# A change to a kernel

A Trainium2 kernel in raw Bass. Each change is traced through the code before it is run; then its result is given, and at the end why.

## The inputs

From the reference program:

~~~python
kernel_name = 'mk_decoder_postln_d1_seqx_r8_88a288'
~~~

The reference program's inputs, by name, type and shape:

~~~text
x: float32 [32, 64, 128]
ctx_1024: float32 [32, 64, 128]
mask_BxS2_fk1: float32 [32, 64]
L0_attn_W_aiv: float32 [128, 3072]
L0_attn_decay_bias: float32 [1024]
L0_attn_W_mix: float32 [1024, 128]
L0_attn_b_mix: float32 [128]
L0_xattn_Wp: float32 [128, 128]
L0_xattn_bp: float32 [128]
L0_ffn_routing_W: float32 [8, 128]
L0_ffn_expert_bias: float32 [8]
L0_ffn_sW1: float32 [128, 64]
L0_ffn_sb1: float32 [64]
L0_ffn_sW2: float32 [64, 128]
L0_ffn_sb2: float32 [128]
L0_ffn_rW1: float32 [8, 128, 64]
L0_ffn_rb1: float32 [8, 64]
L0_ffn_rW2: float32 [8, 64, 128]
L0_ffn_rb2: float32 [8, 128]
~~~

## The kernel

This version passes the check below.

~~~python
import concourse.bass as bass
from concourse import mybir
from contextlib import ExitStack
def decoder_layer(nc, x, ctx_in, mask, w_aiv, decay_bias, w_mix, b_mix, wp, bp, routing_w,
                  expert_bias, s_w1, s_b1, s_w2, s_b2, r_w1, r_b1, r_w2, r_b2, out):
    F32, BF16, U32 = mybir.dt.float32, mybir.dt.bfloat16, mybir.dt.uint32
    ALU, ACT, AXX = mybir.AluOpType, mybir.ActivationFunctionType, mybir.AxisListType.X
    B, S, D = x.shape
    P = 128
    SEQ_T = P // S
    TILES = B * S // P
    TG = 4
    GROUPS = TILES // TG
    TOK = TG * P
    SEQ_G = TG * SEQ_T
    REC = w_mix.shape[0]
    CT = REC // P
    PAD = S + 1
    LEN = SEQ_G * PAD
    NH = 16
    DK = D // NH
    HH = NH // 2
    PAIRS = HH // 2
    UNITS = 2 * TG
    VC = DK + 1
    E, HID = r_b1.shape
    MT = E * HID // P
    EPS, TINY, CLAMP = 1e-5, 1e-10, 1e-4
    GSTART = 1.0 / TINY
    NEG = -1e9
    with ExitStack() as stack:
        def sb(name, shape, dt=F32):
            return stack.enter_context(nc.sbuf_tensor(name, shape, dt))
        def sem(name):
            return stack.enter_context(nc.semaphore(name))
        x_nat = sb("x_nat", [P, TILES, D])
        ctx_nat = sb("ctx_nat", [P, TILES, D])
        ctx_key = sb("ctx_key", [P, B, D])
        waiv_sb = sb("waiv_sb", [P, 3, REC])
        wmix_sb = sb("wmix_sb", [P, CT, D])
        w1_sb = sb("w1_sb", [P, (E + 1) * HID])
        w2_sb = sb("w2_sb", [P, MT + 1, D])
        b2_sb = sb("b2_sb", [E + 1, D])
        wp_nat = sb("wp_nat", [P, D])
        wpT = sb("wpT", [P, D])
        rw_nat = sb("rw_nat", [E, D])
        rwT = sb("rwT", [P, E])
        NV = CT + MT + 1 + TILES
        R_B1, R_MASK = CT, CT + MT + 1
        vec_rows = sb("vec_rows", [NV, P])
        vec = sb("vec", [P, NV])
        mask_rows = sb("mask_rows", [B, SEQ_T, S])
        mask_key = sb("mask_key", [P, B])
        mask_pair = sb("mask_pair", [SEQ_T, TILES, S])
        key_bias = sb("key_bias", [SEQ_T, TILES, S], BF16)
        row_bias = sb("row_bias", [1, 2 * D + E])
        bias_bc = sb("bias_bc", [P, 2 * D + E])
        ones_row = sb("ones_row", [1, P])
        ident = sb("ident", [P, P])
        kmask = sb("kmask", [P, HH])
        sel = sb("sel", [E + 1, MT, P])
        ind = sb("ind", [SEQ_T, P], BF16)
        iota_i = sb("iota_i", [P, TG * E], mybir.dt.int32)
        iota_f = sb("iota_f", [P, TG, E])
        restart = sb("restart", [P, LEN])
        xT = sb("xT", [P, TILES * P])
        cT = sb("cT", [P, TILES, P])
        a_buf = sb("a_buf", [P, CT, LEN])
        q_buf = sb("q_buf", [P, CT, LEN])
        h_buf = sb("h_buf", [P, CT, LEN])
        iv_buf = sb("iv_buf", [P, CT, TOK])
        r1 = sb("r1", [P, TG, D])
        x1 = sb("x1", [P, TG, D])
        x1T = sb("x1T", [P, TOK])
        kexp = [sb(f"kexp{n}", [P, HH, P]) for n in range(2)]
        v2 = [sb(f"v2{n}", [P, SEQ_T, HH, 2 * VC]) for n in range(TG)]
        prob = [sb(f"prob{n}", [P, HH * S]) for n in range(2)]
        probT = [sb(f"probT{n}", [P, HH * S]) for n in range(2)]
        smax = sb("smax", [P, 2, HH])
        mask_q = sb("mask_q", [P, TG])
        rden = sb("rden", [P, 2, NH])
        rdenm = sb("rdenm", [P, 2, NH])
        attn = sb("attn", [P, TG, D])
        attnT = sb("attnT", [P, TOK])
        r2 = sb("r2", [P, TG, D])
        x2 = sb("x2", [P, TG, D])
        x2T = sb("x2T", [P, TOK])
        lg = sb("lg", [P, TG, E])
        top = sb("top", [P, TG, 8])
        top_i = sb("top_i", [P, TG, 8], U32)
        top_f = sb("top_f", [P, TG, 8])
        rt = [sb(f"rt{n}", [P, TG, E]) for n in range(12)]
        cf = sb("cf", [P, TG, E + 1])
        cfT = sb("cfT", [E + 1, TOK])
        hs = sb("hs", [P, MT + 1, TOK])
        hw = ctx_nat[:, :, :].rearrange("p (m t) d -> p m (t d)", m=MT)
        r3 = sb("r3", [P, TG, D])
        y_out = sb("y_out", [P, TG, D])
        norm_sb = {n: (sb(f"st{n}", [P, TG, 6]), sb(f"mv{n}", [P, TG, 2]),
                       sb(f"ln{n}", [P, TG]), sb(f"rstd{n}", [P, TG])) for n in (1, 2, 3)}
        bank = [stack.enter_context(nc.psum_tensor(f"bank{n}", [P, 512], F32)) for n in range(8)]
        ZA, ZI, ZV, MIX, SC0, SC1, TR, PV = bank
        x_in = [sem(f"x_in{g}") for g in range(GROUPS)]
        ctx_in_s = [sem(f"ctx_in{g}") for g in range(GROUPS)]
        key_in = sem("key_in")
        waiv_in = [sem(f"waiv_in{n}") for n in range(4)]
        small_in = sem("small_in")
        w_in = sem("w_in")
        out_done = sem("out_done")
        ident_made = sem("ident_made")
        const_made = sem("const_made")
        pool_step = sem("pool_step")
        dve_const = sem("dve_const")
        prep_tr = sem("prep_tr")
        prep_copied = sem("prep_copied")
        xb_made = sem("xb_made")
        za_ready, zi_ready, zv_ready = sem("za_ready"), sem("zi_ready"), sem("zv_ready")
        a_made, i_made, a2_made, s_made = sem("a_made"), sem("i_made"), sem("a2_made"), sem("s_made")
        a_clamped, iv_made, g_made = sem("a_clamped"), sem("iv_made"), sem("g_made")
        sig_made, u_made, h_made = sem("sig_made"), sem("u_made"), sem("h_made")
        mix_ready = sem("mix_ready")
        res_made = {n: sem(f"res_made{n}") for n in (1, 2, 3)}
        st_made = {n: sem(f"st_made{n}") for n in (1, 2, 3)}
        mv_made = {n: sem(f"mv_made{n}") for n in (1, 2, 3)}
        dev_made = {n: sem(f"dev_made{n}") for n in (1, 2, 3)}
        rstd_made = {n: sem(f"rstd_made{n}") for n in (1, 2, 3)}
        xn_made = {n: sem(f"xn_made{n}") for n in (1, 2, 3)}
        x1T_ready, x1T_made = sem("x1T_ready"), sem("x1T_made")
        kexp_made, v2_made = sem("kexp_made"), sem("v2_made")
        score_ready, max_made, shifted = sem("score_ready"), sem("max_made"), sem("shifted")
        exp_made, pT_ready, pT_made, pv_ready = sem("exp_made"), sem("pT_ready"), sem("pT_made"), sem("pv_ready")
        rden_made, rdenm_made, attn_made = sem("rden_made"), sem("rdenm_made"), sem("attn_made")
        maskq_made = sem("maskq_made")
        attnT_ready, attnT_made, wp_ready = sem("attnT_ready"), sem("attnT_made"), sem("wp_ready")
        x2T_ready, x2T_made = sem("x2T_ready"), sem("x2T_made")
        lg_ready, lg_made = sem("lg_ready"), sem("lg_made")
        top_made, topi_made, topf_made = sem("top_made"), sem("topi_made"), sem("topf_made")
        nabs_made, expl_made, ln1p_made = sem("nabs_made"), sem("expl_made"), sem("ln1p_made")
        route_step = sem("route_step")
        sp_made, act_made, cf_made = sem("sp_made"), sem("act_made"), sem("cf_made")
        cfT_ready, cfT_made = sem("cfT_ready"), sem("cfT_made")
        cb_ready, hid_ready, silu_made, hw_made = sem("cb_ready"), sem("hid_ready"), sem("silu_made"), sem("hw_made")
        y_ready = sem("y_ready")
        w_in_act = sem("w_in_act")
        kb_made = sem("kb_made")
        pick_step = sem("pick_step")
        eps_col = sb("eps_col", [P, 1])
        PREP = ["vec", "mask", "x0", "wp", "rw", "bias"] + [f"x{g}" for g in range(1, GROUPS)] + \
               [f"c{g}" for g in range(GROUPS)]
        prep_at = lambda name: PREP.index(name) + 1
        prep_bank = lambda n: (SC0, SC1, TR, PV)[n % 4]
        PREP_BIAS, PREP_ALL = prep_at("bias"), len(PREP)
        PREP_X = [prep_at(f"x{g}") for g in range(GROUPS)]
        EARLY = prep_at("x0")
        SMALL = 12
        DVE_CONSTS = 8
        ROUTE = 5
        PICK = 6
        seqs = lambda buf, ct: buf[:, ct, :].rearrange("p (s k) -> p s k", k=PAD)[:, :, 1:PAD]
        flat = lambda ap: ap.rearrange("p t d -> p (t d)")
        toks = lambda ap: ap.rearrange("p (s k) -> p s k", k=S)
        tile = lambda ap, t: ap[:, t * P:(t + 1) * P]
        def head_start(engine, *sems):
            for s in sems:
                engine.sem_inc(s, 1)
        def groups(engine, body):
            body(0, None)
            with engine.Fori(1, GROUPS) as i:
                body(i, i - 1)
            body(None, GROUPS - 1)
        block = stack.enter_context(nc.Block())
        @block.sync
        def _(sp):
            sp.sem_inc(out_done, 16)
            tok = lambda a: a.rearrange("(t b) s d -> (b s) t d", b=SEQ_T)
            w3 = w_aiv.rearrange("d (p c) -> d p c", p=3)
            sp.dma_start(x_nat[:, 0:TG, :], tok(x)[:, 0:TG, :]).then_inc(x_in[0], 16)
            for n in range(4):
                cols = slice(n * REC // 4, (n + 1) * REC // 4)
                sp.dma_start(waiv_sb[:, :, cols], w3[:, :, cols]).then_inc(waiv_in[n], 16)
            for g in range(1, GROUPS):
                ts = slice(g * TG, (g + 1) * TG)
                sp.dma_start(x_nat[:, ts, :], tok(x)[:, ts, :]).then_inc(x_in[g], 16)
            for g in range(GROUPS):
                ts = slice(g * TG, (g + 1) * TG)
                sp.dma_start(ctx_nat[:, ts, :], tok(ctx_in)[:, ts, :]).then_inc(ctx_in_s[g], 16)
            for half in range(2):
                sp.dma_start(ctx_key[half * S:(half + 1) * S, :, :],
                             ctx_in.rearrange("b s d -> s b d")).then_inc(key_in, 16)
            sp.dma_start(w1_sb[:, 0:E * HID].rearrange("d (e h) -> d e h", e=E),
                         r_w1.rearrange("e d h -> d e h")).then_inc(w_in, 16)
            sp.dma_start(w1_sb[:, E * HID:], s_w1).then_inc(w_in, 16)
            sp.dma_start(w2_sb[:, 0:MT, :], r_w2.rearrange("(m e) h d -> (e h) m d", e=2)).then_inc(w_in, 16)
            sp.dma_start(w2_sb[0:HID, MT, :], s_w2).then_inc(w_in, 16)
            sp.dma_start(b2_sb[0:E, :], r_b2).then_inc(w_in, 16)
            sp.dma_start(b2_sb[E:E + 1, :], s_b2.rearrange("(a d) -> a d", a=1)).then_inc(w_in, 16)
            out_t = out.rearrange("(t b) s d -> (b s) t d", b=SEQ_T)
            def store(gA, gB):
                if gB is None:
                    return
                sp.wait_ge(xn_made[3], gB * TG + TG + 1)
                sp.dma_start(out_t[:, bass.ds(gB * TG, TG), :], y_out[:, :, :]).then_inc(out_done, 16)
            with sp.Fori(0, GROUPS) as g:
                store(None, g)
            sp.wait_ge(out_done, 16 * GROUPS + 16)
        @block.gpsimd
        def _(pool):
            head_start(pool, v2_made)
            steps = [0]
            def step(ins):
                steps[0] += 1
                ins.then_inc(pool_step, 1)
                pool.wait_ge(pool_step, steps[0])
            step(nc.gpsimd.memset(ident[:, :], 0.0))
            nc.gpsimd.affine_select(out=ident[:, :], in_=ident[:, :], compare_op=ALU.not_equal, fill=1.0, base=0,
                                    pattern=[[-1, P]], channel_multiplier=1).then_inc(ident_made, 1)
            for half in range(2):
                km = kmask[half * S:(half + 1) * S, :]
                step(nc.gpsimd.memset(km, float(DK) ** -0.5))
                step(nc.gpsimd.affine_select(out=km, in_=km, compare_op=ALU.is_ge, fill=0.0, base=0,
                                             pattern=[[-DK, HH]], channel_multiplier=1))
                step(nc.gpsimd.affine_select(out=km, in_=km, compare_op=ALU.is_ge, fill=0.0, base=DK - 1,
                                             pattern=[[DK, HH]], channel_multiplier=-1))
            step(nc.gpsimd.memset(sel[:, :, :], 0.0))
            nc.gpsimd.affine_select(out=sel[:, :, :].rearrange("e m (b h) -> e m b h", b=2),
                                    in_=sel[:, :, :].rearrange("e m (b h) -> e m b h", b=2),
                                    compare_op=ALU.not_equal, fill=1.0, base=0,
                                    pattern=[[-2, MT], [-1, 2], [0, HID]], channel_multiplier=1).then_inc(const_made, 1)
            step(nc.gpsimd.memset(ind[:, :], 0.0))
            nc.gpsimd.affine_select(out=ind[:, :].rearrange("b (c q) -> b c q", c=SEQ_T),
                                    in_=ind[:, :].rearrange("b (c q) -> b c q", c=SEQ_T),
                                    compare_op=ALU.not_equal, fill=1.0, base=0,
                                    pattern=[[-1, SEQ_T], [0, S]], channel_multiplier=1).then_inc(const_made, 1)
            nc.gpsimd.iota(iota_i[:, :], pattern=[[0, TG], [1, E]], base=0, channel_multiplier=0).then_inc(const_made, 1)
            for n in range(TG):
                step(nc.gpsimd.memset(v2[n][:, :, :, :], 0.0))
                step(nc.gpsimd.memset(v2[n][0:S, :, :, DK:VC], 1.0))
                step(nc.gpsimd.memset(v2[n][S:P, :, :, VC + DK:2 * VC], 1.0))
            for g in range(GROUPS):
                pool.wait_ge(prep_copied, PREP_BIAS)
                pool.wait_ge(prep_copied, PREP_X[g])
                xg = x_nat[:, g * TG:(g + 1) * TG, :]
                nc.gpsimd.tensor_tensor(xg, xg, bias_bc[:, None, 0:D].to_broadcast([P, TG, D]),
                                        ALU.add).then_inc(xb_made, 1)
            pool.wait_ge(prep_copied, PREP_ALL)
            pool.wait_ge(key_in, 32)
            with pool.Fori(0, GROUPS) as g:
                for t in range(TG):
                    n = t % 2
                    pool.wait_ge(score_ready, g * UNITS + max(0, 2 * (t - 1)) + 1)
                    pool.wait_ge(v2_made, 2 * (g * TG + t) + 1)
                    nc.gpsimd.tensor_tensor(kexp[n][:, :, :],
                                            cT[:, bass.ds(g * TG + t, 1), :].to_broadcast([P, HH, P]),
                                            kmask[:, :, None].to_broadcast([P, HH, P]), ALU.mult).then_inc(kexp_made, 1)
                    pool.wait_ge(pv_ready, g * UNITS + 1)
                    pool.wait_ge(kexp_made, g * TG + t + 1)
                    for half in range(2):
                        if half:
                            pool.wait_ge(v2_made, 2 * (g * TG + t) + 1 + 1)
                        rows = slice(half * S, (half + 1) * S)
                        seq = bass.ds((g * TG + t) * SEQ_T, SEQ_T)
                        src = ctx_key[rows, seq, :].rearrange("k b (n h d) -> k b n h d", h=2, d=DK)[:, :, :, half, :]
                        nc.gpsimd.tensor_tensor(v2[t][rows, :, :, half * VC:half * VC + DK], src,
                                                mask_key[rows, seq][:, :, None, None].to_broadcast([S, SEQ_T, HH, DK]),
                                                ALU.mult).then_inc(v2_made, 1)
        @block.tensor
        def _(pe):
            def prep(n):
                name, to = PREP[n], prep_bank(n)
                if n >= 4:
                    pe.wait_ge(prep_copied, n - 3)
                if name == "vec":
                    pe.wait_ge(small_in, 16 * SMALL)
                    pe.wait_ge(dve_const, 1)
                    last = nc.tensor.transpose(to[:, 0:NV], vec_rows[:, :], ident[0:NV, 0:NV])
                elif name == "mask":
                    last = nc.tensor.transpose(to[:, 0:B], mask_rows[:, :, :].rearrange("b c s -> b (c s)"), ident[0:B, 0:B])
                elif name == "wp":
                    last = nc.tensor.transpose(to[:, 0:D], wp_nat[:, :], ident[:, :])
                elif name == "rw":
                    last = nc.tensor.transpose(to[:, 0:E], rw_nat[:, :], ident[0:E, 0:E])
                elif name == "bias":
                    pe.wait_ge(dve_const, 2)
                    last = nc.tensor.matmul(to[:, 0:2 * D + E], ones_row[:, :], row_bias[:, :], start=True, stop=True)
                else:
                    src, came = (x_nat, x_in) if name[0] == "x" else (ctx_nat, ctx_in_s)
                    g = int(name[1:])
                    pe.wait_ge(came[g], 16)
                    for t in range(TG):
                        last = nc.tensor.transpose(tile(to, t), src[:, g * TG + t, :], ident[:, :])
                last.then_inc(prep_tr, 1)
            def project(g, ct):
                if isinstance(g, int):
                    pe.wait_ge(waiv_in[ct // 2], 16)
                for p, (z, ready) in enumerate(((ZA, za_ready), (ZI, zi_ready), (ZV, zv_ready))):
                    if not (isinstance(g, int) and ct == 0):
                        pe.wait_ge((a_made, i_made, iv_made)[p], g * CT + ct)
                    if not isinstance(g, int) and ct == 0:
                        if p < 2:
                            pe.wait_ge(hw_made, (g - 1) * MT + 1)
                        else:
                            pe.wait_ge(res_made[3], g - 1 + 1)
                    nc.tensor.matmul(z[:, :], waiv_sb[:, p, ct * P:(ct + 1) * P], xT[:, bass.ds(g * TOK, TOK)],
                                     start=True, stop=True).then_inc(ready, 1)
            def mix(g, ct):
                pe.wait_ge(h_made, g * CT + ct + 1)
                for s in range(SEQ_G):
                    half, t = s % SEQ_T, s // SEQ_T
                    last = nc.tensor.matmul(MIX[half * S:(half + 1) * S, t * D:(t + 1) * D],
                                            h_buf[:, ct, s * PAD + 1:(s + 1) * PAD], wmix_sb[:, ct, :],
                                            start=(ct == 0 and t == 0), stop=(ct == CT - 1), skip_group_check=True)
                if ct == CT - 1:
                    last.then_inc(mix_ready, 1)
            def scores(g, u):
                t, half = divmod(u, 2)
                to = (SC0, SC1)[half]
                if u == 0:
                    pe.wait_ge(x1T_made, g + 1)
                if half == 0:
                    pe.wait_ge(kexp_made, g * TG + t + 1)
                if u >= 2:
                    pe.wait_ge(shifted, g * UNITS + u - 1)
                else:
                    pe.wait_ge(silu_made, g * (MT + 1) + 1)
                pe.nop(nofuse=True)
                nc.tensor.matmul(to[:, :], ind[:, :],
                                 key_bias[:, bass.ds(g * TG + t, 1), :].to_broadcast([SEQ_T, HH, S]),
                                 start=True, stop=False, skip_group_check=True)
                rows = slice(half * S, (half + 1) * S)
                for b in range(SEQ_T):
                    last = nc.tensor.matmul(to[b * S:(b + 1) * S, :], x1T[rows, t * P + b * S:t * P + (b + 1) * S],
                                            kexp[t % 2][rows, :, b * S:(b + 1) * S],
                                            start=False, stop=True, skip_group_check=True)
                last.then_inc(score_ready, 1)
            def turn_probs(g, u):
                pe.wait_ge(exp_made, g * UNITS + u + 1)
                pe.wait_ge(pT_made, g * UNITS + u + 1)
                for p in range(PAIRS):
                    last = nc.tensor.transpose(tile(TR, p), tile(prob[u % 2], p), ident[:, :])
                last.then_inc(pT_ready, 1)
            def values(g, u):
                t, half = divmod(u, 2)
                pe.wait_ge(pT_made, g * UNITS + u + 1 + 1)
                if half == 0:
                    pe.wait_ge(v2_made, 2 * (g * TG + t + 1) + 1)
                    pe.wait_ge(attn_made, g * TG + t + 1)
                for p in range(PAIRS):
                    pair = half * PAIRS + p
                    for b in range(SEQ_T):
                        last = nc.tensor.matmul(PV[b * S:(b + 1) * S, pair * 2 * VC:(pair + 1) * 2 * VC],
                                                probT[u % 2][:, p * P + b * S:p * P + (b + 1) * S],
                                                v2[t][:, b, pair, :], start=True, stop=True)
                last.then_inc(pv_ready, 1)
            def turn(to, src):
                for t in range(TG):
                    last = nc.tensor.transpose(tile(to, t), src[:, t, :], ident[:, :])
                return last
            def turn_attn(g):
                pe.wait_ge(attn_made, g * TG + TG + 1)
                pe.wait_ge(pT_made, g * UNITS + UNITS + 1)
                turn(TR, attn).then_inc(attnT_ready, 1)
            def out_proj(g):
                pe.wait_ge(attnT_made, g + 1)
                pe.wait_ge(shifted, g * UNITS + UNITS)
                for t in range(TG):
                    nc.tensor.matmul(tile(SC0, t), ones_row[:, :], row_bias[:, D:2 * D], start=True, stop=False)
                    last = nc.tensor.matmul(tile(SC0, t), tile(attnT, t), wpT[:, :], start=False, stop=True)
                last.then_inc(wp_ready, 1)
            def turn_x2(g):
                pe.wait_ge(xn_made[2], g * TG + TG + 1)
                turn(SC1, x2).then_inc(x2T_ready, 1)
            def logits(g):
                pe.wait_ge(x2T_made, g + 1)
                for t in range(TG):
                    last = nc.tensor.matmul(TR[:, t * E:(t + 1) * E], tile(x2T, t), rwT[:, :], start=True, stop=True)
                last.then_inc(lg_ready, 1)
            def hidden(g, m):
                width = P if m < MT else HID
                if m == 0:
                    pe.wait_ge(res_made[2], g + 1)
                elif m >= 2:
                    pe.wait_ge(silu_made, g * (MT + 1) + m - 1 + 1)
                nc.tensor.matmul((SC0, SC1)[m % 2][0:width, :], w1_sb[:, m * P:m * P + width], x2T[:, :],
                                 start=True, stop=True).then_inc(hid_ready, 1)
            def turn_cf(g):
                pe.wait_ge(cf_made, g + 1)
                for t in range(TG):
                    last = nc.tensor.transpose(TR[0:E + 1, t * P:(t + 1) * P], cf[:, t, :], ident[:, :])
                last.then_inc(cfT_ready, 1)
            def spread_cf(gA, g, m):
                if m == 0:
                    pe.wait_ge(cfT_made, g + 1)
                if m < 2:
                    if gA is not None:
                        pe.wait_ge((a_made, i_made)[m], gA * CT + CT)
                else:
                    pe.wait_ge(hw_made, g * MT + m - 1 + 1)
                nc.tensor.matmul((ZA, ZI)[m % 2][:, :], sel[:, m, :], cfT[:, :], start=True, stop=True).then_inc(cb_ready, 1)
            def experts_out(gA, g):
                if gA is not None:
                    pe.wait_ge(iv_made, gA * CT + CT)
                pe.wait_ge(silu_made, (g + 1) * (MT + 1) + 1)
                for part in range(MT + 2):
                    if part >= 2:
                        pe.wait_ge(hw_made, g * MT + part)
                    for t in range(TG):
                        if part == 0:
                            lhsT, rhs = tile(cfT, t), b2_sb[:, :]
                        elif part == 1:
                            lhsT, rhs = tile(hs[0:HID, MT, :], t), w2_sb[0:HID, MT, :]
                        else:
                            lhsT, rhs = tile(hw[:, part - 2, :], t), w2_sb[:, part - 2, :]
                        last = nc.tensor.matmul(ZV[:, t * D:(t + 1) * D], lhsT, rhs, start=(part == 0 and t == 0),
                                                stop=(part == MT + 1), skip_group_check=True)
                last.then_inc(y_ready, 1)
            def turn_x1(gA, gB):
                pe.wait_ge(xn_made[1], gA * TG + TG + 1)
                if gB is not None:
                    pe.wait_ge(cfT_made, gB + 1)
                else:
                    pe.wait_ge(prep_copied, PREP_ALL)
                turn(TR, x1).then_inc(x1T_ready, 1)
            def iteration(gA, gB):
                A, Bs = gA is not None, gB is not None
                for q in range(TG):
                    if Bs:
                        if q > 1:
                            values(gB, 2 * q - 3)
                        scores(gB, 2 * q)
                        scores(gB, 2 * q + 1)
                    if A:
                        project(gA, 2 * q)
                    if Bs and q:
                        turn_probs(gB, 2 * q - 2)
                    if A:
                        project(gA, 2 * q + 1)
                    if Bs and q:
                        turn_probs(gB, 2 * q - 1)
                        values(gB, 2 * q - 2)
                    if A and q == TG - 1:
                        mix0(gA)
                        mix(gA, 1)
                if not Bs:
                    for n in range(EARLY, len(PREP)):
                        prep(n)
                    pe.wait_ge(w_in, 16 * 6)
                    pe.wait_ge(const_made, 3)
                    pe.wait_ge(kb_made, 2)
                if Bs:
                    values(gB, UNITS - 3)
                    turn_probs(gB, UNITS - 2)
                    values(gB, UNITS - 2)
                    turn_probs(gB, UNITS - 1)
                if A:
                    mix(gA, 2)
                if Bs:
                    values(gB, UNITS - 1)
                    turn_attn(gB)
                if A:
                    mix(gA, 3)
                if Bs:
                    out_proj(gB)
                if A:
                    mix(gA, 4)
                if Bs:
                    turn_x2(gB)
                if A:
                    mix(gA, 5)
                if Bs:
                    logits(gB)
                    for m in range(MT + 1):
                        hidden(gB, m)
                if A:
                    mix(gA, 6)
                    mix(gA, 7)
                if Bs:
                    turn_cf(gB)
                    for m in range(MT):
                        spread_cf(gA, gB, m)
                    experts_out(gA, gB)
                if A:
                    turn_x1(gA, gB)
            def mix0(g):
                if isinstance(g, int):
                    pe.wait_ge(w_in_act, 16)
                else:
                    pe.wait_ge(res_made[1], g)
                mix(g, 0)
            head_start(pe, score_ready, pT_ready, pv_ready, attnT_ready, x1T_ready)
            pe.wait_ge(ident_made, 1)
            pe.wait_ge(small_in, 16 * SMALL)
            for n in range(EARLY):
                prep(n)
            pe.wait_ge(prep_copied, EARLY)
            groups(pe, iteration)
        @block.scalar
        def _(act):
            head_start(act, silu_made, pT_made, dev_made[1], dev_made[2], dev_made[3])
            row = lambda v: v.rearrange("(a n) -> a n", a=1)
            act.wait_ge(dve_const, 1)
            act.dma_start(vec_rows[0:CT, :], decay_bias.rearrange("(c p) -> c p", p=P)).then_inc(small_in, 16)
            act.dma_start(vec_rows[R_B1:R_B1 + MT, :], r_b1.rearrange("(m e) h -> m (e h)", e=2)).then_inc(small_in, 16)
            act.dma_start(vec_rows[R_B1 + MT:R_B1 + MT + 1, 0:HID], row(s_b1)).then_inc(small_in, 16)
            act.dma_start(vec_rows[R_MASK:NV, :], mask.rearrange("(t b) s -> t (b s)", b=SEQ_T)).then_inc(small_in, 16)
            for c in range(SEQ_T):
                act.dma_start(mask_rows[:, c, :], mask).then_inc(small_in, 16)
            act.dma_start(mask_pair[:, :, :], mask.rearrange("(t b) s -> b t s", b=SEQ_T)).then_inc(small_in, 16)
            act.dma_start(row_bias[:, 0:D], row(b_mix)).then_inc(small_in, 16)
            act.dma_start(row_bias[:, D:2 * D], row(bp)).then_inc(small_in, 16)
            act.dma_start(row_bias[:, 2 * D:], row(expert_bias)).then_inc(small_in, 16)
            act.dma_start(wp_nat[:, :], wp).then_inc(small_in, 16)
            act.dma_start(rw_nat[:, :], routing_w).then_inc(small_in, 16)
            act.dma_start(wmix_sb[:, :, :], w_mix.rearrange("(c p) d -> p c d", p=P)).then_inc(w_in_act, 16)
            def prep_copy(n):
                name, src = PREP[n], prep_bank(n)
                dst = {"vec": vec[:, :], "mask": mask_key[:, :], "wp": wpT[:, :], "rw": rwT[:, :], "bias": bias_bc[:, :]}.get(name)
                if dst is None:
                    g = int(name[1:])
                    dst = xT[:, g * TOK:(g + 1) * TOK] if name[0] == "x" else flat(cT[:, g * TG:(g + 1) * TG, :])
                act.wait_ge(prep_tr, n + 1)
                nc.scalar.activation(dst, src[:, 0:dst.shape[1]], ACT.Copy).then_inc(prep_copied, 1)
            def gates(g, ct):
                first = isinstance(g, int)
                act.wait_ge(za_ready, g * CT + ct + 1)
                if not first:
                    act.wait_ge(h_made, (g - 1) * CT + ct + 1)
                nc.scalar.activation(seqs(a_buf, ct), toks(ZA[:, :]), ACT.Sigmoid, bias=vec[:, ct:ct + 1]).then_inc(a_made, 1)
                act.wait_ge(zi_ready, g * CT + ct + 1)
                if not first:
                    act.wait_ge(sig_made, (g - 1) * CT + ct + 1)
                nc.scalar.activation(iv_buf[:, ct, :], ZI[:, :], ACT.Sigmoid).then_inc(i_made, 1)
            def square(g, ct):
                act.wait_ge(a_clamped, g * CT + ct + 1)
                if not isinstance(g, int):
                    act.wait_ge(h_made, (g - 1) * CT + ct + 1)
                nc.scalar.activation(seqs(q_buf, ct), seqs(a_buf, ct), ACT.Square).then_inc(a2_made, 1)
            def gate_sqrt(g, ct):
                act.wait_ge(a2_made, g * CT + ct + 1)
                nc.scalar.activation(seqs(q_buf, ct), seqs(q_buf, ct), ACT.Sqrt, bias=1.0, scale=-1.0).then_inc(s_made, 1)
            def exps(g, u):
                act.wait_ge(shifted, g * UNITS + u + 1)
                nc.scalar.activation(prob[u % 2][:, :], prob[u % 2][:, :], ACT.Exp).then_inc(exp_made, 1)
            def probs_turned(g, u):
                act.wait_ge(pT_ready, g * UNITS + u + 1 + 1)
                act.wait_ge(pv_ready, g * UNITS + max(0, u - 1) + 1)
                nc.scalar.activation(probT[u % 2][:, :], TR[:, :], ACT.Copy).then_inc(pT_made, 1)
            def deviation(n, g):
                act.wait_ge(mv_made[n], g * TG + TG)
                act.wait_ge(rstd_made[n], g + 1)
                nc.scalar.activation(norm_sb[n][2][:, :], norm_sb[n][1][:, :, 1], ACT.Sqrt,
                                     bias=eps_col[:, :]).then_inc(dev_made[n], 1)
            def iteration(gA, gB):
                A, Bs = gA is not None, gB is not None
                for q in range(TG):
                    if A:
                        gates(gA, 2 * q)
                    if Bs and q:
                        probs_turned(gB, 2 * q - 2)
                    if A:
                        gates(gA, 2 * q + 1)
                        square(gA, 2 * q)
                        square(gA, 2 * q + 1)
                    if Bs and q:
                        probs_turned(gB, 2 * q - 1)
                    if Bs:
                        exps(gB, 2 * q)
                        exps(gB, 2 * q + 1)
                    if A and q == 1:
                        for ct in range(0, 4):
                            gate_sqrt(gA, ct)
                if A and not Bs:
                    for ct in range(4, CT):
                        gate_sqrt(gA, ct)
                    for n in range(EARLY, len(PREP)):
                        prep_copy(n)
                if Bs:
                    probs_turned(gB, UNITS - 2)
                    probs_turned(gB, UNITS - 1)
                    if A:
                        gate_sqrt(gA, 4)
                        gate_sqrt(gA, 5)
                    act.wait_ge(attnT_ready, gB + 2)
                    nc.scalar.activation(attnT[:, :], TR[:, :], ACT.Copy).then_inc(attnT_made, 1)
                    if A:
                        gate_sqrt(gA, 6)
                        gate_sqrt(gA, 7)
                    deviation(2, gB)
                    act.wait_ge(x2T_ready, gB + 1)
                    nc.scalar.activation(x2T[:, :], SC1[:, :], ACT.Copy).then_inc(x2T_made, 1)
                    for m in range(MT + 1):
                        silu(gB, m)
                    nc.scalar.preload_act_table_set("natural_log_exp_and_others")
                    act.wait_ge(nabs_made, gB + 1)
                    nc.scalar.activation(rt[1][:, :, :], rt[0][:, :, :], ACT.Exp).then_inc(expl_made, 1)
                    act.wait_ge(route_step, gB * ROUTE + 1)
                    nc.scalar.activation(rt[3][:, :, :], rt[2][:, :, :], ACT.Ln).then_inc(ln1p_made, 1)
                    act.wait_ge(sp_made, gB + 1)
                    nc.scalar.activation(rt[9][:, :, :], rt[8][:, :, :], ACT.Sqrt).then_inc(act_made, 1)
                    act.wait_ge(cfT_ready, gB + 1)
                    nc.scalar.activation(cfT[:, :], TR[0:E + 1, :], ACT.Copy).then_inc(cfT_made, 1)
                if A:
                    deviation(1, gA)
                    act.wait_ge(x1T_ready, gA + 2)
                    nc.scalar.activation(x1T[:, :], TR[:, :], ACT.Copy).then_inc(x1T_made, 1)
                if Bs:
                    deviation(3, gB)
            def silu(g, m):
                width = P if m < MT else HID
                act.wait_ge(hid_ready, g * (MT + 1) + m + 1)
                nc.scalar.activation(hs[0:width, m, :], (SC0, SC1)[m % 2][0:width, :], ACT.Silu,
                                     bias=vec[0:width, R_B1 + m:R_B1 + m + 1]).then_inc(silu_made, 1)
            for n in range(EARLY):
                prep_copy(n)
            act.wait_ge(prep_copied, EARLY)
            act.wait_ge(dve_const, DVE_CONSTS)
            groups(act, iteration)
        @block.vector
        def _(dve):
            head_start(dve, attn_made, hw_made, res_made[3], rstd_made[1], rstd_made[2], rstd_made[3], xn_made[1], xn_made[2], xn_made[3])
            nc.vector.memset(vec_rows[:, :], 0.0).then_inc(dve_const, 1)
            nc.vector.memset(ones_row[:, :], 1.0).then_inc(dve_const, 1)
            nc.vector.memset(eps_col[:, :], EPS).then_inc(dve_const, 1)
            nc.vector.memset(cf[:, :, E:], 1.0).then_inc(dve_const, 1)
            pads = lambda buf: buf.rearrange("p (s k) -> p s k", k=PAD)[:, :, 0]
            nc.vector.memset(restart[:, :], 0.0).then_inc(dve_const, 1)
            nc.vector.memset(a_buf[:, :, :].rearrange("p c (s k) -> p (c s) k", k=PAD)[:, :, 0], 0.0).then_inc(dve_const, 1)
            nc.vector.memset(q_buf[:, :, :].rearrange("p c (s k) -> p (c s) k", k=PAD)[:, :, 0], 0.0).then_inc(dve_const, 1)
            dve.wait_ge(dve_const, 5)
            nc.vector.memset(pads(restart[:, :]), GSTART).then_inc(dve_const, 1)
            dve.wait_ge(small_in, 16 * SMALL)
            nc.vector.tensor_scalar(key_bias[:, :, :], mask_pair[:, :, :], 0.0, NEG, ALU.is_equal, ALU.mult).then_inc(kb_made, 1)
            dve.wait_ge(const_made, 3)
            nc.vector.tensor_copy(flat(iota_f[:, :, :]), iota_i[:, :]).then_inc(kb_made, 1)
            dve.wait_ge(dve_const, DVE_CONSTS)
            dve.wait_ge(kb_made, 2)
            def scan_decay(g, ct):
                dve.wait_ge(a_made, g * CT + ct + 1)
                nc.vector.tensor_scalar(seqs(a_buf, ct), seqs(a_buf, ct), TINY, 1.0, ALU.max, ALU.min).then_inc(a_clamped, 1)
                dve.wait_ge(i_made, g * CT + ct + 1)
                dve.wait_ge(zv_ready, g * CT + ct + 1)
                nc.vector.tensor_tensor(iv_buf[:, ct, :], ZV[:, :], iv_buf[:, ct, :], ALU.mult).then_inc(iv_made, 1)
                dve.wait_ge(a_clamped, g * CT + ct + 1)
                if not isinstance(g, int) and ct == 0:
                    dve.wait_ge(mix_ready, g)
                nc.vector.tensor_tensor_scan(h_buf[:, ct, :], a_buf[:, ct, :], restart[:, :], 0.0,
                                             ALU.mult, ALU.add).then_inc(g_made, 1)
            def scan_state(g, ct):
                at = g * CT + ct + 1
                dve.wait_ge(s_made, at)
                dve.wait_ge(iv_made, at)
                nc.vector.scalar_tensor_tensor(seqs(q_buf, ct), seqs(q_buf, ct), CLAMP, toks(iv_buf[:, ct, :]),
                                               ALU.max, ALU.mult).then_inc(sig_made, 1)
                dve.wait_ge(sig_made, at)
                dve.wait_ge(g_made, at)
                nc.vector.scalar_tensor_tensor(q_buf[:, ct, :], h_buf[:, ct, :], 1.0, q_buf[:, ct, :],
                                               ALU.min, ALU.mult).then_inc(u_made, 1)
                dve.wait_ge(u_made, at)
                nc.vector.tensor_tensor_scan(h_buf[:, ct, :], a_buf[:, ct, :], q_buf[:, ct, :], 0.0,
                                             ALU.mult, ALU.add).then_inc(h_made, 1)
            def shift(g, u):
                to = (SC0, SC1)[u % 2]
                s3 = lambda a: a.rearrange("p (h k) -> p h k", k=S)
                dve.wait_ge(score_ready, g * UNITS + u + 1 + 1)
                nc.vector.tensor_reduce(smax[:, u % 2, :], s3(to[:, :]), AXX, ALU.max).then_inc(max_made, 1)
                dve.wait_ge(max_made, g * UNITS + u + 1)
                dve.wait_ge(pT_ready, g * UNITS + max(0, u - 1) + 1)
                nc.vector.tensor_tensor(s3(prob[u % 2][:, :]), s3(to[:, :]),
                                        smax[:, u % 2, :].unsqueeze(2).to_broadcast([P, HH, S]),
                                        ALU.subtract).then_inc(shifted, 1)
            def attend(g, t):
                pv = PV[:, 0:NH * VC].rearrange("p (h c) -> p h c", c=VC)
                dve.wait_ge(pv_ready, g * UNITS + 2 * t + 2 + 1)
                nc.vector.reciprocal(rden[:, t % 2, :], pv[:, :, DK]).then_inc(rden_made, 1)
                dve.wait_ge(rden_made, g * TG + t + 1)
                dve.wait_ge(maskq_made, g + 1)
                nc.vector.tensor_scalar(rdenm[:, t % 2, :], rden[:, t % 2, :], mask_q[:, t:t + 1], None,
                                        ALU.mult).then_inc(rdenm_made, 1)
                dve.wait_ge(rdenm_made, g * TG + t + 1)
                if t == 0:
                    dve.wait_ge(attnT_ready, g + 1)
                nc.vector.tensor_tensor(attn[:, t, :].rearrange("p (h c) -> p h c", c=DK), pv[:, :, 0:DK],
                                        rdenm[:, t % 2, :].unsqueeze(2).to_broadcast([P, NH, DK]),
                                        ALU.mult).then_inc(attn_made, 1)
            def stats(n, g, r):
                st, mv, ln, rs = norm_sb[n]
                dve.wait_ge(res_made[n], g + (2 if n == 3 else 1))
                for t in range(TG):
                    nc.vector.bn_stats(st[:, t, :], r[:, t, :]).then_inc(st_made[n], 1)
                dve.wait_ge(dev_made[n], g + 1)
                for t in range(TG):
                    dve.wait_ge(st_made[n], g * TG + t + 1)
                    dve.nop(nofuse=True)
                    nc.vector.bn_aggr(mv[:, t, :], st[:, t, :]).then_inc(mv_made[n], 1)
            def normalise(n, g, r, xn):
                st, mv, ln, rs = norm_sb[n]
                dve.wait_ge(dev_made[n], g + 2)
                nc.vector.reciprocal(rs[:, :], ln[:, :]).then_inc(rstd_made[n], 1)
                dve.wait_ge(rstd_made[n], g + 2)
                for t in range(TG):
                    nc.vector.tensor_scalar(xn[:, t, :], r[:, t, :], mv[:, t, 0:1], rs[:, t:t + 1],
                                            ALU.subtract, ALU.mult).then_inc(xn_made[n], 1)
            def residual1(g):
                dve.wait_ge(mix_ready, g + 1)
                dve.wait_ge(xb_made, g + 1)
                nc.vector.tensor_tensor(flat(r1[:, :, :]), MIX[:, :],
                                        x_nat[:, bass.ds(g * TG, TG), :].rearrange("p t d -> p (t d)"),
                                        ALU.add).then_inc(res_made[1], 1)
                stats(1, g, r1)
            def norm1(gA):
                dve.wait_ge(x1T_ready, gA + 1)
                normalise(1, gA, r1, x1)
            def residual2(g):
                dve.wait_ge(wp_ready, g + 1)
                for t in range(TG):
                    last = nc.vector.scalar_tensor_tensor(r2[:, t, :], tile(SC0, t), mask_q[:, t:t + 1], x1[:, t, :],
                                                          ALU.mult, ALU.add)
                last.then_inc(res_made[2], 1)
                stats(2, g, r2)
            def route_logits(g):
                dve.wait_ge(lg_ready, g + 1)
                nc.vector.tensor_tensor(lg[:, :, :], TR[:, 0:TG * E].rearrange("p (t e) -> p t e", e=E),
                                        bias_bc[:, None, 2 * D:].to_broadcast([P, TG, E]), ALU.add).then_inc(lg_made, 1)
                dve.wait_ge(lg_made, g + 1)
                nc.vector.scalar_tensor_tensor(rt[0][:, :, :], lg[:, :, :], -1.0, lg[:, :, :], ALU.mult, ALU.min).then_inc(nabs_made, 1)
                for t in range(TG):
                    nc.vector.max(top[:, t, :], lg[:, t, :]).then_inc(top_made, 1)
                for t in range(TG):
                    dve.wait_ge(top_made, g * TG + t + 1)
                    dve.nop(nofuse=True)
                    nc.vector.max_index(top_i[:, t, :], top[:, t, :], lg[:, t, :]).then_inc(topi_made, 1)
                dve.wait_ge(topi_made, g * TG + TG)
                nc.vector.tensor_copy(top_f[:, :, :], top_i[:, :, :]).then_inc(topf_made, 1)
            def route_combine(g):
                step = lambda n: dve.wait_ge(route_step, g * ROUTE + n)
                e, u, dlt, dg, rc = rt[1], rt[2], rt[4], rt[5], rt[6]
                dve.wait_ge(expl_made, g + 1)
                nc.vector.tensor_scalar(u[:, :, :], e[:, :, :], 1.0, None, ALU.add).then_inc(route_step, 1)
                step(1)
                nc.vector.tensor_scalar(dlt[:, :, :], u[:, :, :], 1.0, None, ALU.subtract).then_inc(route_step, 1)
                nc.vector.tensor_scalar(rt[11][:, :, :], u[:, :, :], 1.0, None, ALU.is_equal).then_inc(route_step, 1)
                step(2)
                nc.vector.tensor_scalar(dg[:, :, :], dlt[:, :, :], 1e-30, None, ALU.max).then_inc(route_step, 1)
                step(4)
                nc.vector.reciprocal(rc[:, :, :], dg[:, :, :]).then_inc(route_step, 1)
                dve.wait_ge(topf_made, g + 1)
                pick = lambda n: top_f[:, :, n:n + 1].to_broadcast([P, TG, E])
                nc.vector.tensor_tensor(rt[10][:, :, :], iota_f[:, :, :], pick(0), ALU.is_equal).then_inc(pick_step, 1)
                nc.vector.tensor_tensor(rt[7][:, :, :], iota_f[:, :, :], pick(1), ALU.is_equal).then_inc(pick_step, 1)
                dve.wait_ge(pick_step, g * PICK + 2)
                nc.vector.tensor_tensor(rt[10][:, :, :], rt[10][:, :, :], rt[7][:, :, :], ALU.add).then_inc(pick_step, 1)
                dve.wait_ge(ln1p_made, g + 1)
                step(5)
                nc.vector.tensor_tensor(rt[3][:, :, :], rt[3][:, :, :], rc[:, :, :], ALU.mult).then_inc(pick_step, 1)
                dve.wait_ge(pick_step, g * PICK + 4)
                nc.vector.tensor_tensor(rt[3][:, :, :], rt[3][:, :, :], rt[11][:, :, :], ALU.add).then_inc(pick_step, 1)
                dve.wait_ge(pick_step, g * PICK + 5)
                nc.vector.tensor_tensor(rt[3][:, :, :], rt[3][:, :, :], e[:, :, :], ALU.mult).then_inc(pick_step, 1)
                dve.wait_ge(pick_step, g * PICK + 6)
                nc.vector.scalar_tensor_tensor(rt[8][:, :, :], lg[:, :, :], 0.0, rt[3][:, :, :], ALU.max, ALU.add).then_inc(sp_made, 1)
                dve.wait_ge(act_made, g + 1)
                nc.vector.tensor_tensor(cf[:, :, 0:E], rt[9][:, :, :], rt[10][:, :, :], ALU.mult).then_inc(cf_made, 1)
            def weigh(g, m):
                dve.wait_ge(cb_ready, g * MT + m + 1)
                dve.wait_ge(silu_made, g * (MT + 1) + m + 1 + 1)
                nc.vector.tensor_tensor(hw[:, m, :], (ZA, ZI)[m % 2][:, :], hs[:, m, :], ALU.mult).then_inc(hw_made, 1)
            def residual3(g):
                dve.wait_ge(y_ready, g + 1)
                nc.vector.tensor_tensor(flat(r3[:, :, :]), ZV[:, :], flat(x2[:, :, :]), ALU.add).then_inc(res_made[3], 1)
                stats(3, g, r3)
            def norm3(g):
                dve.wait_ge(out_done, 16 * g + 16)
                normalise(3, g, r3, y_out)
            def iteration(gA, gB):
                A, Bs = gA is not None, gB is not None
                if Bs:
                    dve.wait_ge(prep_copied, PREP_ALL)
                    nc.vector.tensor_copy(mask_q[:, :], vec[:, bass.ds(R_MASK + gB * TG, TG)]).then_inc(maskq_made, 1)
                for q in range(TG):
                    for ct in (2 * q, 2 * q + 1):
                        if A:
                            scan_decay(gA, ct)
                        if Bs:
                            shift(gB, ct)
                        if A and q >= 2:
                            scan_state(gA, ct - 4)
                    if Bs and q >= 2:
                        attend(gB, q - 2)
                if Bs:
                    attend(gB, 2)
                    attend(gB, 3)
                if A:
                    scan_state(gA, 4)
                if Bs:
                    residual2(gB)
                if A:
                    scan_state(gA, 5)
                if Bs:
                    normalise(2, gB, r2, x2)
                if A:
                    scan_state(gA, 6)
                if Bs:
                    route_logits(gB)
                if A:
                    scan_state(gA, 7)
                if A:
                    residual1(gA)
                if Bs:
                    route_combine(gB)
                    for m in range(MT):
                        weigh(gB, m)
                if A:
                    norm1(gA)
                if Bs:
                    residual3(gB)
                    norm3(gB)
            groups(dve, iteration)
_INS = ['x', 'ctx_1024', 'mask_BxS2_fk1', 'L0_attn_W_aiv', 'L0_attn_decay_bias', 'L0_attn_W_mix',
        'L0_attn_b_mix', 'L0_xattn_Wp', 'L0_xattn_bp', 'L0_ffn_routing_W', 'L0_ffn_expert_bias',
        'L0_ffn_sW1', 'L0_ffn_sb1', 'L0_ffn_sW2', 'L0_ffn_sb2', 'L0_ffn_rW1', 'L0_ffn_rb1',
        'L0_ffn_rW2', 'L0_ffn_rb2']
_OUTS = [((32, 64, 128), 'float32')]
def kernel(**inputs):
    import numpy as _np
    import concourse.bacc as _bacc
    from concourse import mybir as _mybir
    from concourse.bass_utils import run_bass_kernel_spmd as _run
    nc = _bacc.Bacc("TRN2", target_bir_lowering=False, num_devices=1)
    arrays, args = {}, []
    for name in _INS:
        a = _np.ascontiguousarray(inputs[name])
        arrays[f"in_{name}_dram"] = a
        args.append(nc.dram_tensor(f"in_{name}_dram", a.shape, _mybir.dt.from_np(a.dtype), kind="ExternalInput").ap())
    for i, (shape, dtype) in enumerate(_OUTS):
        dt = _mybir.dt.from_np(_np.dtype(dtype))
        args.append(nc.dram_tensor(f"out_{i}_dram", shape, dt, kind="ExternalOutput").ap())
    decoder_layer(nc, *args)
    r = _run(nc, [arrays], core_ids=[0])
    return r.results[0]["out_0_dram"]
~~~

## The check

Each version is built for the chip and then run in the instruction-level simulator with its race detector on. The run must end, and the outputs must be finite and agree with the reference within bounds. A version can fail by a data race, a semaphore race, a deadlock, NaN or inf, wrong values, a read of memory that it has not written, or a refusal by the build. The simulator fills memory that was never written with NaN and refuses most reads of bytes that still belong to an earlier tile.

## Change 1, to the kernel above

~~~diff
--- before.py
+++ after.py
@@ -558,13 +558,14 @@
                         probs_turned(gB, 2 * q - 2)
                     if A:
                         gates(gA, 2 * q + 1)
-                        square(gA, 2 * q)
-                        square(gA, 2 * q + 1)
                     if Bs and q:
                         probs_turned(gB, 2 * q - 1)
                     if Bs:
                         exps(gB, 2 * q)
                         exps(gB, 2 * q + 1)
+                    if A:
+                        square(gA, 2 * q)
+                        square(gA, 2 * q + 1)
                     if A and q == 1:
                         for ct in range(0, 4):
                             gate_sqrt(gA, ct)
@@ -633,12 +634,13 @@
             nc.vector.tensor_copy(flat(iota_f[:, :, :]), iota_i[:, :]).then_inc(kb_made, 1)
             dve.wait_ge(dve_const, DVE_CONSTS)
             dve.wait_ge(kb_made, 2)
-            def scan_decay(g, ct):
+            def clamp_gate(g, ct):
                 dve.wait_ge(a_made, g * CT + ct + 1)
                 nc.vector.tensor_scalar(seqs(a_buf, ct), seqs(a_buf, ct), TINY, 1.0, ALU.max, ALU.min).then_inc(a_clamped, 1)
                 dve.wait_ge(i_made, g * CT + ct + 1)
                 dve.wait_ge(zv_ready, g * CT + ct + 1)
                 nc.vector.tensor_tensor(iv_buf[:, ct, :], ZV[:, :], iv_buf[:, ct, :], ALU.mult).then_inc(iv_made, 1)
+            def scan_decay(g, ct):
                 dve.wait_ge(a_clamped, g * CT + ct + 1)
                 if not isinstance(g, int) and ct == 0:
                     dve.wait_ge(mix_ready, g)
@@ -776,15 +778,19 @@
                     dve.wait_ge(prep_copied, PREP_ALL)
                     nc.vector.tensor_copy(mask_q[:, :], vec[:, bass.ds(R_MASK + gB * TG, TG)]).then_inc(maskq_made, 1)
                 for q in range(TG):
-                    for ct in (2 * q, 2 * q + 1):
+                    for n in (2 * q, 2 * q + 1):
                         if A:
-                            scan_decay(gA, ct)
+                            clamp_gate(gA, n)
                         if Bs:
-                            shift(gB, ct)
-                        if A and q >= 2:
-                            scan_state(gA, ct - 4)
+                            shift(gB, n)
                     if Bs and q >= 2:
                         attend(gB, q - 2)
+                    if A:
+                        scan_decay(gA, 2 * q)
+                        scan_decay(gA, 2 * q + 1)
+                    if A and q >= 2:
+                        scan_state(gA, 2 * q - 4)
+                        scan_state(gA, 2 * q - 3)
                 if Bs:
                     attend(gB, 2)
                     attend(gB, 3)
~~~

### Trace

1. The diff, in order.
- ACT `iteration`: `square(gA, 2q)` and `square(gA, 2q+1)` move from before `probs_turned(gB, 2q-1)` to after `exps(gB, 2q+1)`. This touches `q_buf`, `a_buf`, `a_clamped`, `h_made` and `a2_made`.
- DVE: `scan_decay` is cut in two. `clamp_gate` keeps the clamp of `a_buf` and the ZV product into `iv_buf`. `scan_decay` keeps the wait on `a_clamped`, the `mix_ready` wait and the scan into `h_buf` with `g_made`.
- DVE `iteration`: each q becomes clamp(2q), shift(2q), clamp(2q+1), shift(2q+1), attend(q-2), scan_decay of both, then scan_state(2q-4) and scan_state(2q-3). No buffer, shape, bank or count is new.

2. Increment totals. Each trip with A still makes 8 each of `a_clamped`, `iv_made`, `g_made`, `a2_made`, `h_made`. Thresholds such as `g * CT + ct + 1` run in ct order, and ct order is kept within each helper (clamp 0..7, scan_decay 0..7, scan_state 0..7, square 0..7). Each of these semaphores has one incrementing engine, and the skill page on PSUM calls the ScalarE and VectorE queues strict FIFO. Is `a_clamped >= g*8+1` satisfiable by a wrong increment now that clamp(1) issues before scan_decay(0)? The first increment of the group is clamp(0)'s; clamp(1)'s is the second, so the threshold cannot be met without the first.

3. Does `scan_decay` lose a wait with the split? It reads `a_buf[ct]` and `restart`. `dve.wait_ge(a_clamped, g * CT + ct + 1)` stays directly in it, and it covers the clamp's write, which the Trainium skill's VectorE page says program order alone would not make visible. `restart` and the pad columns are covered by the earlier `dve_const` wait. No read of `iv_buf` occurs there. Closed by the kept wait.

4. Old readers of `h_buf`. In trip g=1, scan_decay(1,0) overwrites what `mix` of g=0 read. `if not isinstance(g, int) and ct == 0: dve.wait_ge(mix_ready, g)` stands in the new `scan_decay`, and ct=0 is still the first scan of the trip. `mix_ready` rises after the last matmul of ct=7, and TensorE matmuls complete in order, so all eight slices are free. The clamps now ahead of that wait touch only `a_buf`, `iv_buf` and ZV.

5. Old users of `a_buf`, `iv_buf` and `q_buf`. Gates wait `h_made` (g-1)*8+ct+1 before rewriting `a_buf`, and `sig_made` before rewriting `iv_buf`. The clamp waits `a_made`, and the product waits `i_made` and `zv_ready`. `square` carries its `a_clamped` and previous `h_made` waits inside the helper, so moving it drops nothing. `square(ct)` may now overlap scan_decay(ct) on another engine, but both only read `a_buf`. `gate_sqrt` waits `a2_made`, and scan_state waits `s_made`, `iv_made`, `sig_made`, `g_made` and `u_made` as before.

6. Deadlock, q=0 and q=1. With A and Bs, PE issues scores 0 and 1, project 0, project 1. DVE clamp(0) needs project(0) and gates(0); shift(0) needs scores(0); clamp(1) needs project(1), which needs `iv_made` 8g+1 from clamp(0). ACT then runs exps(0), exps(1), which need shift(0), shift(1); neither depends on a square. Squares 0 and 1 follow with their clamps done. At q=1, turn_probs(0) needs exp(0), which is ahead of the squares on ACT. shift(3) needs `pT_ready` 8g+3, so turn_probs(0) and turn_probs(1); turn_probs(1) needs probs_turned(0), which ACT issues before gates(3). Then exps(2), exps(3), squares 2 and 3, and gate_sqrt 0..3 run. Nothing in DVE's q=1 waits for `s_made`.

7. Deadlock, q=2. PE: values(1), scores 4 and 5, project(4), turn_probs(2), project(5), turn_probs(3), values(2). DVE: clamp(4), shift(4) with `pT_ready` 8g+4 from turn_probs(2), clamp(5), shift(5) with 8g+5 from turn_probs(3), attend(0). attend(0) waits `pv_ready` 8g+3, met by values(0) and values(1). values(2) waits `attn_made` 4g+2, given by attend(0), and PE has already issued turn_probs(3) by then. ACT: gates(4), probs_turned(2), gates(5), probs_turned(3), with `pv_ready` 8g+3 already available, then exps 4 and 5, then squares. Is there a ring through scan_state(0), now after attend(0)? It needs `s_made` 8g+1, sent by ACT in q=1 after exps(3), which needs only shift(3). No ring.

8. Deadlock, q=3 and the tail. PE: values(3), scores, project(6), turn_probs(4), project(7), turn_probs(5), values(4), then mix(0), mix(1). values(4) waits `attn_made` 4g+3 from attend(1), which follows shift(7); shift(7) needs `pT_ready` 8g+7, i.e. turn_probs(5), issued before values(4). mix(1) needs `h_made` 8g+2 from DVE's q=2. Later PE runs mix(2) before values(7), and DVE's attend(3) needs values(7); mix(2) needs scan_state(2), issued at the end of DVE's q=3, ahead of attend(3), on `s_made` from ACT's q=1. ACT reaches probs_turned(6) after squares 6 and 7, whose clamps precede shift(7). The tail order closes.

9. First and last trips. With Bs false, the DVE order is clamp 2q, clamp 2q+1, both scans, then states; PE project(2q+1) needs `iv_made` from clamp(2q), which comes first. mix0 in q=3 needs scan_state(0) from q=2, and gate_sqrt(0) from ACT's q=1. The prep transposes follow mix(1). With A false, only shifts and attends remain, in the passing order apart from nothing removed.

10. PSUM and new neighbours. attend(0) reads PV after `pv_ready` 8g+3, and values(2) is held by `attn_made`; same for attend(1). Next to each other, clamp(5) and shift(5) use different banks (ZV, SC1). Can the shift's reduce into `smax[:, u % 2]` overtake the subtract of u-2? scores(u) waits `shifted` 8g+u-1, and the reduce waits scores(u), so the older subtract has completed. Two back-to-back scans write different `h_buf` slices. All operands keep their engines and dtypes and start at partition 0.

11. Exp, Square and Sqrt now alternate differently on ACT. The skill's ScalarE page says a back-end pass places a load before each activation needing one, so only time changes.

12. No fault stands. The riskiest new access is scan_decay's read of `a_buf` and write of `h_buf`, separated from the clamp; the retained `a_clamped` and `mix_ready` waits close it. The rings through attend, values, mix and the later squares all resolve. The forecast is a pass.

Verdict before the run: it passes the check (chance of passing: 95 in 100).

### Result

The version passed the check.

## Why change 1 passed

A near version deadlocked:

~~~text
DeadlockException: Deadlock detected!
simulate(): machine quiescent with 10 timeline(s) still parked — deadlock:
  Core 0: DVE waits for PE, PE waits for DVE.
  The program has branches, so an instruction said to be still to come may never run.
  Core 0: DVE is stuck at I-1973 (TensorTensor, kernel.py:669): pT_ready (Sem163) is 2 and must be >= 3. PE I-651 (Matmult, kernel.py:339) adds 1 on each pass of its loop, and PE is stuck in that loop at I-659; 15 more instructions would add to it.
[cut]
~~~

From that version to this one:

~~~diff
--- before.py
+++ after.py
@@ -779,10 +779,9 @@
                     nc.vector.tensor_copy(mask_q[:, :], vec[:, bass.ds(R_MASK + gB * TG, TG)]).then_inc(maskq_made, 1)
                 for q in range(TG):
-                    if Bs:
-                        shift(gB, 2 * q)
-                        shift(gB, 2 * q + 1)
-                    if A:
-                        clamp_gate(gA, 2 * q)
-                        clamp_gate(gA, 2 * q + 1)
+                    for n in (2 * q, 2 * q + 1):
+                        if A:
+                            clamp_gate(gA, n)
+                        if Bs:
+                            shift(gB, n)
                     if Bs and q >= 2:
                         attend(gB, q - 2)
~~~

The easiest place to break was `project(gA, 3)` standing between `turn_probs(gB, 0)` and `turn_probs(gB, 1)` on PE. Its ZV matmul waits `iv_made` for `g * CT + ct`. In the first loop trip (gA = 1, gB = 0) that is 11, so it needs the product in `clamp_gate(gA, 2)`. `shift(gB, 3)` waits `pT_ready` for 3: one head start plus `turn_probs` 0 and 1.

The loop `for n in (2 * q, 2 * q + 1):` issues `clamp_gate(gA, n)` ahead of `shift(gB, n)`. So clamp(2) is issued before shift(3), `iv_made` reaches 11, PE passes `project(3)`, and `turn_probs(1)` follows.

The near version issued shift(2) and shift(3) before either clamp. `iv_made` then stood at 10, PE could not pass `project(3)`, and `pT_ready` stayed at 2. The message prints exactly that: DVE stuck in a TensorTensor because "pT_ready (Sem163) is 2 and must be >= 3", with PE stuck at I-659. It does not say what I-659 waits for; likely the ZV matmul of `project(3)`.

The rule comes from the code's waits: on each in-order queue, the instruction that frees the other engine must be issued before the wait that needs that engine.

On a chip. No chip run of this version is shown, and a pass in the simulator leaves that open.

The trace in hindsight. The forecast was right. Steps 6 and 7, which run the PE, ACT and DVE queues against each other, decided it.



Step 6 has a gap at the critical place: it ties turn_probs(1) to "probs_turned(0)" but omits `project(3)` ahead of it on PE, which needs `iv_made` 11 from clamp(2) when gA = 1. The same dependency is stated for project(1) at q=0, and step 9 states "project(2q+1) needs `iv_made` from clamp(2q)", but only for the trip without B.

The pass settles, in the simulator only, the doubts about rings through `attend`, `values`, the early mixes and the later squares. Step 11's table-load order rested on the back-end pass described in the Trainium skill; no step rested on left-out lines.

To carry over. When work is regrouped on one in-order engine between two interleaved pipelines, list for each wait the other engine's instructions queued ahead of its increment, and check that whatever they wait for is issued before that wait.
